# Paired weight folds on two row groups, fewer fold slots, and a leaner Pool prologue and accumulate path

A Trainium2 kernel in raw Bass, reviewed for correctness before it was run.

## The reference

~~~python
import numpy as np
import jax
import jax.numpy as jnp
def _softmax(x, axis=-1):
    return jax.nn.softmax(x, axis=axis)
def _gelu(x):
    return jax.nn.gelu(x, approximate=True)
def _silu(x):
    return jax.nn.silu(x)
def _sigmoid(x):
    return jax.nn.sigmoid(x)
def _layernorm(x, axis=-1, eps=1e-05):
    m = jnp.mean(x, axis=axis, keepdims=True)
    v = jnp.var(x, axis=axis, keepdims=True)
    return (x - m) / jnp.sqrt(v + eps)
def _scatter_add(tgt, idx, src, axis=0):
    return tgt.at[idx].add(src)
def _segment_sum(src, seg, n):
    return jax.ops.segment_sum(src, seg, n)
kernel_name = 'mk_xattn_ffn_d1_seqx_r8_81d914'
def setup_inputs(seed: int=0):
    np.random.seed(seed)
    _w = jnp.asarray
    def _rec_inputs():
        import jax
        import jax.numpy as jnp
        _rk = jax.random.key(seed)
        x = -0.0002928 + 1 * jax.random.normal(jax.random.fold_in(_rk, 1), (8, 56, 128), jnp.float32)
        _lenS = 56 - jax.random.randint(jax.random.fold_in(_rk, 7), (8,), 0, max(1, 56 // 4) + 1, jnp.int32)
        _lenS2 = 1500 - jax.random.randint(jax.random.fold_in(_rk, 8), (8,), 0, max(1, 1500 // 4) + 1, jnp.int32)
        _ctx_1024P = jax.random.normal(jax.random.fold_in(_rk, 11), (8, 16, 128), jnp.float32)
        _ctx_1024c = jax.random.dirichlet(jax.random.fold_in(_rk, 511), 0.3 * jnp.ones((16,), jnp.float32), (8, 1500))
        _ctx_1024t = jnp.einsum('bsk,bkd->bsd', _ctx_1024c, _ctx_1024P)
        _ctx_1024t = _ctx_1024t * jax.lax.rsqrt(jnp.mean(jnp.square(_ctx_1024t)) + 1e-12) * 0.953939
        ctx_1024 = -1.39393e-06 + 0.999914 * (_ctx_1024t + 0.3 * jax.random.normal(jax.random.fold_in(_rk, 611), (8, 1500, 128), jnp.float32))
        _validS = jnp.arange(56)[None, :] < _lenS[:, None]
        _validS2 = jnp.arange(1500)[None, :] < _lenS2[:, None]
        _causal = jnp.tril(jnp.ones((56, 56), dtype=bool))
        mask_BxS_ik0 = jnp.where(jnp.broadcast_to(_validS[:, :], (8, 56)), 0, 1).astype(jnp.int32)
        return (x, ctx_1024, mask_BxS_ik0)
    x, ctx_1024, mask_BxS_ik0 = _rec_inputs()
    def _L0_xattn_setup():
        import jax, jax.numpy as jnp
        import numpy as np
        HEADS = 16
        DIM_HEAD = 64
        SCALE = DIM_HEAD ** (-0.5)
        MASK_NEG = 1000000.0
        def _split_heads(t):
            b, n, _ = t.shape
            return t.reshape(b, n, HEADS, DIM_HEAD).transpose(0, 2, 1, 3)
        key = jax.random.key(seed)
        ks = jax.random.split(key, 6)
        B, N, M, D = (2, 256, 256, 128)
        inner = HEADS * DIM_HEAD
        x = jax.random.normal(ks[0], (B, N, D), dtype=jnp.float32)
        context = jax.random.normal(ks[1], (B, M, D), dtype=jnp.float32)
        mask = jax.random.randint(ks[2], (B, N), 0, 2, dtype=jnp.int32)
        Wq = jax.random.normal(ks[3], (D, inner), dtype=jnp.float32) * D ** (-0.5)
        Wkv = jax.random.normal(ks[4], (D, 2 * inner), dtype=jnp.float32) * D ** (-0.5)
        Wout = jax.random.normal(ks[5], (inner, D), dtype=jnp.float32) * inner ** (-0.5)
        bout = jnp.zeros((D,), dtype=jnp.float32)
        return {'x': x, 'context': context, 'mask': mask, 'Wq': Wq, 'Wkv': Wkv, 'Wout': Wout, 'bout': bout}
    _L0_xattn_all = _L0_xattn_setup()
    _L0_xattn_in = {k: v for k, v in _L0_xattn_all.items() if k in ('Wq', 'Wkv', 'Wout', 'bout')}
    del _L0_xattn_all
    def _L0_ffn_setup():
        import jax, jax.numpy as jnp
        import numpy as np
        NUM_EXPERTS = 8
        D_MODEL = 128
        D_FF = 512
        BATCH, SEQ = (2, 512)
        key = jax.random.key(seed)
        k_x, k_w1, k_w2 = jax.random.split(key, 3)
        x = jax.random.normal(k_x, (BATCH, SEQ, D_MODEL), dtype=jnp.float32)
        w1 = jax.random.normal(k_w1, (NUM_EXPERTS, D_MODEL, D_FF), dtype=jnp.float32) * (1.0 / np.sqrt(D_MODEL))
        b1 = jnp.zeros((NUM_EXPERTS, D_FF), dtype=jnp.float32)
        w2 = jax.random.normal(k_w2, (NUM_EXPERTS, D_FF, D_MODEL), dtype=jnp.float32) * (1.0 / np.sqrt(D_FF))
        b2 = jnp.zeros((NUM_EXPERTS, D_MODEL), dtype=jnp.float32)
        return {'x': x, 'w1': w1, 'b1': b1, 'w2': w2, 'b2': b2}
    _L0_ffn_all = _L0_ffn_setup()
    _L0_ffn_in = {k: v for k, v in _L0_ffn_all.items() if k in ('w1', 'b1', 'w2', 'b2')}
    del _L0_ffn_all
    return {'x': x, 'ctx_1024': ctx_1024, 'mask_BxS_ik0': mask_BxS_ik0, 'L0_xattn_Wq': _L0_xattn_in['Wq'], 'L0_xattn_Wkv': _L0_xattn_in['Wkv'], 'L0_xattn_Wout': _L0_xattn_in['Wout'], 'L0_xattn_bout': _L0_xattn_in['bout'], 'L0_ffn_w1': _L0_ffn_in['w1'], 'L0_ffn_b1': _L0_ffn_in['b1'], 'L0_ffn_w2': _L0_ffn_in['w2'], 'L0_ffn_b2': _L0_ffn_in['b2']}
def reference(x, ctx_1024, mask_BxS_ik0, L0_xattn_Wq, L0_xattn_Wkv, L0_xattn_Wout, L0_xattn_bout, L0_ffn_w1, L0_ffn_b1, L0_ffn_w2, L0_ffn_b2):
    import jax
    import jax.numpy as jnp
    def _L0_xattn_ref(x, context, mask, Wq, Wkv, Wout, bout):
        import jax, jax.numpy as jnp
        import numpy as np
        HEADS = 16
        DIM_HEAD = 64
        SCALE = DIM_HEAD ** (-0.5)
        MASK_NEG = 1000000.0
        def _split_heads(t):
            b, n, _ = t.shape
            return t.reshape(b, n, HEADS, DIM_HEAD).transpose(0, 2, 1, 3)
        kv = context @ Wkv
        k, v = jnp.split(kv, 2, axis=-1)
        q = x @ Wq
        q, k, v = (_split_heads(q), _split_heads(k), _split_heads(v))
        dots = jnp.einsum('bhnd,bhmd->bhnm', q, k) * SCALE
        dots = dots - (1.0 - mask.astype(jnp.float32))[:, None, :, None] * MASK_NEG
        attn = jax.nn.softmax(dots, axis=-1)
        out = jnp.einsum('bhnm,bhmd->bhnd', attn, v)
        b, h, n, d = out.shape
        out = out.transpose(0, 2, 1, 3).reshape(b, n, h * d)
        return out @ Wout + bout
    def _L0_ffn_ref(x, w1, b1, w2, b2):
        import jax, jax.numpy as jnp
        import numpy as np
        NUM_EXPERTS = 8
        D_MODEL = 128
        D_FF = 512
        BATCH, SEQ = (2, 512)
        B, S, D = x.shape
        E = w1.shape[0]
        T = B * S // E
        tokens = x.reshape(E, T, D)
        h = jnp.einsum('etd,edf->etf', tokens, w1) + b1[:, None, :]
        h = jax.nn.gelu(h)
        y = jnp.einsum('etf,efd->etd', h, w2) + b2[:, None, :]
        return y.reshape(B, S, D)
    x = x + _L0_xattn_ref(_layernorm(x, axis=-1), ctx_1024, mask_BxS_ik0, L0_xattn_Wq, L0_xattn_Wkv, L0_xattn_Wout, L0_xattn_bout)
    x = x + _L0_ffn_ref(_layernorm(x, axis=-1), L0_ffn_w1, L0_ffn_b1, L0_ffn_w2, L0_ffn_b2)
    return x
_drawn_inputs = setup_inputs
def setup_inputs(seed=0):
    import zlib
    import numpy as np
    out = dict(_drawn_inputs(seed))
    spreads = {'L0_xattn_bout': (0.0, 0.1), 'L0_ffn_b1': (0.0, 0.1), 'L0_ffn_b2': (0.0, 0.1)}
    factors = {}
    for name, (base, spread) in spreads.items():
        noise = np.random.default_rng([zlib.crc32(name.encode()), seed]).standard_normal(out[name].shape)
        drawn = base * np.exp(spread * noise) if base else spread * noise
        out[name] = jnp.asarray(drawn.astype(out[name].dtype))
    for name, factor in factors.items():
        out[name] = (out[name] * factor).astype(out[name].dtype)
    return out
~~~

## The kernel before

This version passed the check below.

Parts that the change does not touch are left out, as marked.

~~~python
from contextlib import ExitStack
import concourse.bass as bass
from concourse import mybir
F32 = mybir.dt.float32
F32R = mybir.dt.float32r
I32 = mybir.dt.int32
ALU = mybir.AluOpType
ACT = mybir.ActivationFunctionType
AX = mybir.AxisListType
HEADS = 16
DIM_HEAD = 64
SCALE = DIM_HEAD ** -0.5
MASK_NEG = 1000000.0
LN_EPS = 1e-5
GELU_CUBIC = 0.044715
GELU_SLOPE = 2.0 * (2.0 / 3.141592653589793) ** 0.5
P = 128
class Batch:
    def __init__(self, i, off):
        self.i, self.off, self.parity = i, off, off % 2
    def at(self, c, k):
        if self.i is None:
# ... lines 23 to 32 left out
class Tally:
# ... lines 34 to 43 left out
    def add(self):
        self.n += 1
        return self.value()
def wait(eng, sem, value):
    if not isinstance(value, int) or value > 0:
        eng.wait_ge(sem, value)
def xattn_ffn(nc, x_pairs, ctx, ctx_t, mask_q, wq_t, wk_t, wv_t, w_out, b_out, w1, b1_t, w2, b2, out):
    B, N, D = out.shape
    M = ctx.shape[1]
    E, _, FF = w1.shape
    TM = 12
    MT = M // TM
    Q = HEADS * N
    QT = Q // P
    CH = Q // 2
    KM = 3
    MC = M // KM
    PAIRS = B // 2
    ROUNDS = PAIRS - 1
    FT = FF // P
    HP = HEADS // 2
    TOK = 64
    RING, ACCS, LAST_DMA = 4, 3, 10
    assert D == P and MT * TM == M and QT * P == Q and MC * KM == M and E == B and ACCS < RING < LAST_DMA < TM
    CTXT_LO_AT, QK_LO_AT = [2, 6, 7], [2, 3]
    REFINE_AT, ATT_N_AT, Z_AT = (3, 3), (4, 3), (6, 2)
    QK_HI_AT = (0, 0)
    CTXT_HI_AT = [(0, 1), (0, 2), (1, 0)]
    MAX_AT = [
        [(1, 1), (1, 2), (2, 0), (2, 1), (2, 2), (3, 2), (4, 0), (4, 2), (5, 0), (5, 2), (6, 0),
         (6, 1), (6, 2), (7, 0), (8, 0), (8, 2), (9, 0), (9, 1), (9, 2), (10, 1), (10, 2)],
        [(1, 1), (1, 2), (2, 0), (2, 1), (2, 2), (3, 2), (4, 0), (4, 2), (5, 0), (5, 2), (6, 0),
         (6, 2), (7, 0), (7, 1), (8, 0), (8, 1), (8, 2), (9, 1), (9, 2), (10, 1), (10, 2)],
    ]
    SUM_AT, Y_AT, ZT_AT, HID_AT, OUT_AT = (3, 0), (5, 2), (7, 2), (8, 1), (11, 2)
    SUM_DRAINED = (3, 2)
    FOLD_AT = [(3, 0), (3, 1), (3, 2), (4, 0)]
    SHIFT_AT = (0, 1)
    SEEDED = TM - 2
    BEHIND = 2
    assert all(len(m) == QT * KM and SHIFT_AT < m[0] for m in MAX_AT)
    FIRST_JOBS = 2 + 2 * QT * KM + 2 + 4
    ROUND_JOBS = 2 * (QT * KM + 2 + 2) + 4
    with ExitStack() as stack:
        def sb(name, shape, dt=F32):
            return stack.enter_context(nc.sbuf_tensor(name, shape, dt))
        def sem(name):
            return stack.enter_context(nc.semaphore(name))
        ctx_sb = sb("ctx_sb", [P, 2, TM, D])
        ctxt_raw = sb("ctxt_raw", [P, M])
        ctxt_hi = sb("ctxt_hi", [P, 2, M], F32R)
        ctxt_lo = sb("ctxt_lo", [P, 2, M], F32R)
        qk = sb("qk", [P, B, Q])
        qk_hi = sb("qk_hi", [P, 2, Q], F32R)
        qk_lo = sb("qk_lo", [P, 2, Q], F32R)
        ex_first = sb("ex_first", [P, 2, ACCS, Q])
        ex_ring = sb("ex_ring", [P, RING, Q])
        shift_diag = sb("shift_diag", [P, QT, P], F32R)
        shift_row = sb("shift_row", [P, Q])
# ... lines 103 to 107 left out
        att_n = sb("att_n", [P, HEADS, P])
        wqk_raw = ex_first[:, :, :, :].rearrange("p u r q -> p (u r q)")[:, 0:2 * HP * P].rearrange("p (w j d) -> p w j d", w=2, j=HP)
        wvo_raw = att_n[:, :, :].rearrange("p (w j) d -> p w j d", w=2)
        w_qk = sb("w_qk", [P, HEADS, P])
        w_vo = sb("w_vo", [P, HEADS, P])
# ... lines 113 to 139 left out
        ps_s = stack.enter_context(nc.psum_tensor("ps_s", [P, 2, 2, 512], F32))
        ps_a = stack.enter_context(nc.psum_tensor("ps_a", [P, 2, 512], F32))
        ps_x = stack.enter_context(nc.psum_tensor("ps_x", [P, 2, 512], F32))
        x_in, wvo_in, small_in = sem("x_in"), sem("wvo_in"), sem("small_in")
        wqk_in = [sem("wqk_in_first_half"), sem("wqk_in_second_half")]
        ctxt_in, ffn_in, out_stored = sem("ctxt_in"), sem("ffn_in"), sem("out_stored")
        ctx_in = [sem("ctx_in_even"), sem("ctx_in_odd")]
        const_step, ident_ready = sem("const_step"), sem("ident_ready")
        fold_filled, fold_drained = sem("fold_filled"), sem("fold_drained")
        later_filled, later_drained = sem("later_filled"), sem("later_drained")
        xn_ready, qk_filled, qk_drained = sem("xn_ready"), sem("qk_filled"), sem("qk_drained")
        ctxt_hi_ready, ctxt_lo_ready = sem("ctxt_hi_ready"), sem("ctxt_lo_ready")
        qk_hi_ready, qk_lo_ready = sem("qk_hi_ready"), sem("qk_lo_ready")
        shift_ready, seeded = sem("shift_ready"), sem("seeded")
        scores_ready, ex_ready = sem("scores_ready"), sem("ex_ready")
        ex_summed, pv_done, att_ready = sem("ex_summed"), sem("pv_done"), sem("att_ready")
        job_ready, job_free = sem("job_ready"), sem("job_free")
        inv_ready, att_n_ready = sem("inv_ready"), sem("att_n_ready")
        var_ready, rstd_ready, z_ready = sem("var_ready"), sem("rstd_ready"), sem("z_ready")
        gelu_in_ready, gelu_exp_ready, gelu_ready = sem("gelu_in_ready"), sem("gelu_exp_ready"), sem("gelu_ready")
        gelu_capped, sigmoid_ready = sem("gelu_capped"), sem("sigmoid_ready")
        vec_step, act_step = sem("vec_step"), sem("act_step")
        add_may_go = sem("add_may_go")
        ex_added = [sem("ex_added_first"), sem("ex_added_second"), sem("ex_added_third")]
        ADDS = [sum(t % ACCS == j for t in range(ACCS, LAST_DMA + 1)) for j in range(ACCS)]
        DVE_SUMS = TM - 1 - LAST_DMA + ACCS - 1
        block = stack.enter_context(nc.Block())
        def ex(b, t):
            return ex_first[:, b.parity, t, :] if t < ACCS else ex_ring[:, (t - ACCS) % RING, :]
        def dma_added(eng, b, t):
            eng.wait_ge(ex_added[t % ACCS], b.at(16 * ADDS[t % ACCS], 16 * (t // ACCS)))
        def half(t):
            return t.rearrange("p (c q) -> p c q", c=2)
        def folded_heads(w, n):
            return w[:, :, :].rearrange("p (j r) d -> p r j d", r=2)[:, n % 2, 4 * (n // 2):4 * (n // 2) + 4, :]
        def tokens_of(first, end):
            return xn_t[:, first:end, :].rearrange("p i (e n) -> p (i e) n", e=2)[:, :, 0:N]
        def later_bank(h):
            return ps_a[:, h % 2, 0:(B - 2) * N].rearrange("p (b n) -> p b n", n=N)
        def new_jobs():
            return Tally(ROUND_JOBS, ROUNDS)
        @block.sync
        def _(sp):
            sp.dma_start(x_tok[:, :, :], x_pairs).then_inc(x_in, 16)
            for half_in, j in zip(wqk_in, (0, HP // 2)):
                for w, w_t in enumerate((wq_t, wk_t)):
                    sp.dma_start(wqk_raw[:, w, j:j + HP // 2], w_t[:, j:j + HP // 2]).then_inc(half_in, 16)
            def load_ctxt(b):
                n = b.at(1, 0)
                wait(sp, ctxt_lo_ready, b.at(KM, 0))
                sp.dma_start(ctxt_raw[:, :], ctx_t[bass.ds(n, 1), :, :].rearrange("a d m -> d (a m)")).then_inc(ctxt_in, 16)
            def load_ctx(b):
                n = b.at(1, 0)
                wait(sp, pv_done, b.at(TM, -TM))
                sp.dma_start(ctx_sb[0:MT, b.parity, :, :], ctx[bass.ds(n, 1), :, :].rearrange("a (t p) d -> p (a t) d", t=TM)).then_inc(ctx_in[b.parity], 16)
            def load_batch(b):
# ... lines 196 to 213 left out
            sp.dma_start(bout_sb[:, :], b_out).then_inc(small_in, 16)
            sp.dma_start(wvo_raw[:, 0], wv_t).then_inc(wvo_in, 16)
            sp.dma_start(wvo_raw[:, 1], w_out).then_inc(wvo_in, 16)
            load_ctx(Batch(None, 0))
            load_experts(0)
# ... lines 219 to 222 left out
                load_batch(Batch(i, 4))
                store_pair(i, i * ROUND_JOBS + FIRST_JOBS + ROUND_JOBS)
                load_experts(i + 1)
            load_batch(Batch(None, B - 1))
            store_pair(ROUNDS - 1, FIRST_JOBS + ROUNDS * ROUND_JOBS)
            load_experts(ROUNDS)
            for e, drained in enumerate((2 + 2 + 4, 2 + 2 + 4 + 2 + 4)):
                sp.wait_ge(job_free, FIRST_JOBS + ROUNDS * ROUND_JOBS + drained)
                store_batch(ROUNDS, e)
            sp.wait_ge(out_stored, 32 * PAIRS)
        @block.tensor
        def _(pe):
            jobs = new_jobs()
            def job():
                wait(pe, job_free, jobs.value(jobs.n - 1))
                bank = jobs.n % 2
                jobs.add()
                return ps_x[:, bank, :]
            def fold(bank, raw, n):
                j0, r = 4 * (n // 2), n % 2
                for j in range(j0, j0 + 4):
                    mm = nc.tensor.matmul(bank[:, (j - j0) * P:(j - j0 + 1) * P],
                                          raw[64 * r:64 * r + 64, 0, j, :], raw[64 * r:64 * r + 64, 1, j, :],
                                          start=True, stop=True)
                return mm
            def fold_qk(n):
                wait(pe, fold_drained, n - 1)
                pe.wait_ge(wqk_in[n // 2], 32)
                fold(ps_a[:, n % 2, :], wqk_raw, n).then_inc(fold_filled, 1)
            def fold_vo_job(n):
                bank = job()
                if n == 0:
                    pe.wait_ge(wvo_in, 32)
                fold(bank, wvo_raw, n).then_inc(job_ready, 1)
            def queries(bank, j):
                for k in range(4):
                    mm = nc.tensor.matmul(bank[:, k * 2 * N:(k + 1) * 2 * N].rearrange("p (b n) -> p b n", n=N),
                                          w_qk[:, 4 * j + k, :], tokens_of(0, 1), start=True, stop=True)
                mm.then_inc(qk_filled, 1)
            def later_queries(h):
                wait(pe, later_drained, h - 1)
                nc.tensor.matmul(later_bank(h), w_qk[:, h, :], tokens_of(1, PAIRS), start=True, stop=True).then_inc(later_filled, 1)
            def scores(b, t, between):
                u = b.parity
                seed = t >= 2
                if seed:
                    pe.wait_ge(seeded, b.at(SEEDED, t - 1))
                else:
                    wait(pe, ex_ready, b.at(TM, t - 1))
                if t == 0:
                    if b.i is None and b.off == 0:
                        pe.wait_ge(qk_drained, HEADS // 4)
                    pe.wait_ge(ctxt_lo_ready, b.at(KM, KM))
                    pe.wait_ge(qk_lo_ready, b.at(2, 2))
                rows = slice(t * MT, (t + 1) * MT)
                chunks = [slice(c * CH, (c + 1) * CH) for c in range(2)]
                dst = [ps_s[0:MT, t % 2, c, 0:CH] for c in range(2)]
                for n, (a, q) in enumerate([(ctxt_hi, qk_hi), (ctxt_hi, qk_lo), (ctxt_lo, qk_hi)]):
                    if n == 2:
                        between()
                    for c in range(2):
                        mm = nc.tensor.matmul(dst[c], a[:, u, rows], q[:, u, chunks[c]], start=(n == 0 and not seed),
                                              stop=(n == 2 and seed), skip_group_check=seed)
                if b.i is None and b.off == 0 and t == 0:
                    for h in range(HEADS - BEHIND, HEADS):
                        later_queries(h)
                if not seed:
                    pe.wait_ge(shift_ready, b.at(1, 1))
                    for c in range(2):
                        mm = shift_rows(dst[c], MT, c, start=False)
                mm.then_inc(scores_ready, 1)
            def shift_rows(dst, rows, c, start):
                diag = shift_diag[:, :, :].rearrange("p t q -> p (t q)")
                return nc.tensor.matmul(dst, ones_r[:, 0:rows], diag[:, c * CH:(c + 1) * CH], start=start, stop=True)
            def probs_ctx(b, t, between=None):
                u = b.parity
                pe.wait_ge(ex_ready, b.at(TM, t + 1))
                if t == 0:
                    pe.wait_ge(ctx_in[b.parity], b.at_every_other(16, 16))
                    wait(pe, att_ready, b.at(1, 0))
                    if b.i is None and b.off == 0:
                        pe.wait_ge(later_drained, HEADS)
                for c in range(2):
                    if c == 1 and between is not None:
                        between()
                    mm = nc.tensor.matmul(ps_a[:, c, 0:CH], ctx_sb[0:MT, u, t, :], ex(b, t)[0:MT, c * CH:(c + 1) * CH],
                                          start=(t == 0), stop=(t == TM - 1))
                mm.then_inc(pv_done, 1)
            def max_job(b, k, t):
                bank = job()
                u = b.parity
                nc.tensor.matmul(bank[:, 0:MC], qk_hi[:, u, t * P:(t + 1) * P], ctxt_hi[:, u, k * MC:(k + 1) * MC],
                                 start=True, stop=True).then_inc(job_ready, 1)
            def sum_jobs(b):
                pe.wait_ge(ex_summed, b.at(DVE_SUMS, DVE_SUMS))
                for c in range(2):
                    nc.tensor.matmul(job()[:, 0:CH], ones[0:MT, :], ex_first[0:MT, b.parity, ACCS - 1, c * CH:(c + 1) * CH],
                                     start=True, stop=True).then_inc(job_ready, 1)
            def y_job(pair):
                bank = job()
                for h in range(HEADS):
                    if h == 0:
                        pe.wait_ge(att_n_ready, 1 + (pair.at_pair(1, 2) if pair.half is None else B - 1 + pair.half))
                    if h == HP and pair.half == 1:
                        pe.wait_ge(att_n_ready, 1 + B + 1)
                    mm = nc.tensor.matmul(bank[pair.tokens(), 0:D], att_n[:, h, pair.tokens()], w_vo[:, h, :],
                                          start=(h == 0), stop=(h == HEADS - 1))
                mm.then_inc(job_ready, 1)
            zt_drained = [None]
            def zt_job(pair):
                bank = job()
                pe.wait_ge(z_ready, pair.at_pair(1))
                tokens = pair.tokens()
                nc.tensor.transpose(bank[:, tokens], z[tokens, :], ident[tokens, tokens]).then_inc(job_ready, 1)
                zt_drained[0] = jobs.value()
            def hidden_job(pair):
                bank = job()
                pe.wait_ge(job_free, zt_drained[0])
                pe.wait_ge(ffn_in, pair.at_pair(1, 48))
                for e in pair.experts():
                    for f in range(FT):
                        g = e * FT + f
                        mm = nc.tensor.matmul(bank[:, g * TOK:(g + 1) * TOK], w1_sb[:, e, f * P:(f + 1) * P],
                                              z_t[:, e * TOK:(e + 1) * TOK], start=True, stop=True)
                mm.then_inc(job_ready, 1)
            def out_job(pair):
                bank = job()
                pe.wait_ge(gelu_ready, pair.at_pair(1))
                for e in pair.experts():
                    for f in range(FT):
                        mm = nc.tensor.matmul(bank[e * TOK:(e + 1) * TOK, 0:D], hid[:, e * FT + f, :], w2_sb[:, e, f, :],
                                              start=(f == 0), stop=(f == FT - 1))
                mm.then_inc(job_ready, 1)
            def iteration(b, prepare=True, pair=None):
                def jobs_at(at):
                    if at == SHIFT_AT:
                        for c in range(2):
                            shift_rows(job()[:, 0:CH], P, c, start=True).then_inc(job_ready, 1)
                    if b.off == 0 and at in FOLD_AT:
                        fold_vo_job(FOLD_AT.index(at))
                    if b.off > 0 and at == SUM_AT:
                        sum_jobs(b.later(-1))
                    if prepare and at in MAX_AT[b.parity]:
                        k, t = divmod(MAX_AT[b.parity].index(at), QT)
                        if t == 0:
                            pe.wait_ge(ctxt_hi_ready, b.later(1).at(KM, k + 1))
                        if (k, t) == (0, 0):
                            pe.wait_ge(qk_hi_ready, b.later(1).at(1, 0))
                        max_job(b.later(1), k, t)
                    if pair is not None:
                        for place, do in ((Y_AT, y_job), (ZT_AT, zt_job), (HID_AT, hidden_job), (OUT_AT, out_job)):
                            if at == place:
                                do(pair)
                for t in range(TM):
                    scores(b, t, lambda: jobs_at((t, 0)))
                    jobs_at((t, 1))
                    if t >= 2:
                        probs_ctx(b, t - 2, lambda: jobs_at((t, 2)))
                    elif b.off > 0:
                        probs_ctx(b.later(-1), TM - 2 + t, lambda: jobs_at((t, 2)))
                    else:
                        jobs_at((t, 2))
            def xnt_job(first, end, step):
                bank = job()
                pe.wait_ge(xn_ready, step)
                for i in range(first, end):
                    mm = nc.tensor.transpose(bank[:, (i - first) * P:(i - first + 1) * P], xn_tok[:, i, :], ident[:, :])
                mm.then_inc(job_ready, 1)
            def keep_clock(n):
                for _ in range(n):
                    nc.tensor.matmul(ps_s[:, 1, 1, 0:P], ones[:, :], ones[:, :], start=True, stop=True)
            first = Batch(None, 0)
            pe.wait_ge(vec_step, 1)
            keep_clock(10)
            fold_qk(0)
            fold_qk(1)
            pe.wait_ge(ident_ready, 1)
            xnt_job(0, 1, 1)
            pe.wait_ge(job_free, jobs.value())
            maxima = 0
            def next_max():
                nonlocal maxima
                t, k = divmod(maxima, KM)
                pe.wait_ge(qk_drained, -(-(t + 1) * P // (4 * N)))
                pe.wait_ge(ctxt_hi_ready, k + 1)
                max_job(first, k, t)
                maxima += 1
            def first_queries(j):
                if j % 2 == 0:
                    pe.wait_ge(fold_drained, j + 2)
                queries(ps_s[:, j // 2, j % 2, :], j)
            first_queries(0)
            first_queries(1)
            xnt_job(1, PAIRS, 2)
            xnt_jobs = jobs.value()
            for n in (2, 3):
                fold_qk(n)
                next_max()
            next_max()
            for j in (2, 3):
                first_queries(j)
                next_max()
            pe.wait_ge(job_free, xnt_jobs)
            for h in range(HEADS):
                next_max()
                if h < HEADS - BEHIND:
                    later_queries(h)
            assert maxima == QT * KM
            iteration(Batch(None, 0))
            with pe.Fori(0, ROUNDS) as i:
                jobs.enter(i)
                iteration(Batch(i, 1))
                iteration(Batch(i, 2), pair=Pair(i))
            jobs.leave()
            last = Batch(None, B - 1)
            iteration(last, prepare=False, pair=Pair(None, ROUNDS, half=0))
            for t in range(TM - 2, TM):
# ... lines 440 to 450 left out
        def _(act):
# ... lines 452 to 473 left out
            def att_out(b):
                act.wait_ge(pv_done, b.at(TM, TM))
                act.wait_ge(att_n_ready, b.at(1, 1))
                nc.scalar.copy(half(att[:, :]), ps_a[:, :, 0:CH]).then_inc(att_ready, 1)
            def inverse_sums(b):
                act.wait_ge(att_n_ready, b.at(1, 1))
                logs = []
                def logarithm(c):
                    n = jobs.n
                    jobs.add()
                    act.wait_ge(job_ready, jobs.value(n + 1))
                    nc.scalar.activation(log_sum[:, c * CH:(c + 1) * CH], ps_x[:, n % 2, 0:CH], ACT.Ln).then_inc(act_step, 1)
                    logs.append(steps.add())
                def inverse(c):
                    cols = slice(c * CH, (c + 1) * CH)
                    act.wait_ge(act_step, logs[c])
                    nc.scalar.activation(inv_sum[:, cols], log_sum[:, cols], ACT.Exp, scale=-1.0).then_inc(inv_ready, 1)
                logarithm(0)
                if b.off == B - 1:
# ... lines 493 to 497 left out
                inverse(1)
            def inverse_std(rows, first, end, value):
                act.wait_ge(var_ready, value)
                nc.scalar.activation(logv[rows, first:end], veps[rows, first:end], ACT.Ln).then_inc(act_step, 1)
                act.wait_ge(act_step, steps.add())
                nc.scalar.activation(rstd0[rows, first:end], logv[rows, first:end], ACT.Exp, scale=-0.5).then_inc(rstd_ready, 1)
            def gelu_exp(pair):
                act.wait_ge(gelu_in_ready, pair.at_pair(1))
                g = pair.tokens(2 * FT)
                nc.scalar.activation(hid_e[:, g, :], hid_u[:, g, :], ACT.Exp, scale=-GELU_SLOPE).then_inc(gelu_exp_ready, 1)
            def gelu_sigmoid(pair):
# ... lines 509 to 512 left out
                nc.scalar.activation(hid_u[:, g, :], hid_e[:, g, :], ACT.Exp, scale=-1.0).then_inc(sigmoid_ready, 1)
            def iteration(b, prepare=True, pair=None):
                for t in range(TM):
                    if t == 0:
# ... lines 517 to 534 left out
            def drain_fold(n):
                act.wait_ge(fold_filled, n + 1)
                nc.scalar.copy(folded_heads(w_qk, n), ps_a[:, n % 2, :].rearrange("p (j d) -> p j d", d=P)).then_inc(fold_drained, 1)
            def drain_queries(j):
                act.wait_ge(qk_filled, j + 1)
                src = ps_s[:, j // 2, j % 2, 0:8 * N].rearrange("p (k e n) -> p k e n", k=4, e=2)
                cols = slice(j * 4 * N, (j + 1) * 4 * N)
                nc.scalar.copy(qk_hi[:, 0, cols].rearrange("p (k n) -> p k n", n=N), src[:, :, 0, :])
                nc.scalar.copy(qk[:, 0:2, cols].rearrange("p e (k n) -> p k e n", n=N), src).then_inc(qk_drained, 1)
            def drain_later_queries(h):
                act.wait_ge(later_filled, h + 1)
# ... lines 546 to 578 left out
        def _(dve):
# ... lines 580 to 582 left out
            def step(ins):
                ins.then_inc(vec_step, 1)
                dve.wait_ge(vec_step, steps.add())
            def filled():
                n = jobs.n
                dve.wait_ge(job_ready, jobs.value(n + 1))
                jobs.add()
                return ps_x[:, n % 2, :]
            def add_to_sum(b, n):
# ... lines 592 to 598 left out
                else:
                    j = n - (TM - 1 - LAST_DMA)
                    dma_added(dve, b, max(s for s in range(LAST_DMA + 1) if s % ACCS == j))
                    part = ex_first[0:MT, b.parity, j, :]
                wait(dve, ex_summed, b.at(DVE_SUMS, n))
                nc.vector.tensor_tensor(dst, dst, part, ALU.add).then_inc(ex_summed, 1)
            def max_part(k, t):
                nc.vector.tensor_reduce(chunk_max[:, k, t:t + 1], filled()[:, 0:MC], AX.X, ALU.max).then_inc(job_free, 1)
            def shifts(b):
                dve.wait_ge(job_free, jobs.value())
# ... lines 609 to 620 left out
            def qk_hi_part(b):
                wait(dve, scores_ready, b.at(TM, -TM))
                nc.vector.tensor_copy(qk_hi[:, b.parity, :], b.pick(qk)).then_inc(qk_hi_ready, 1)
            def drain_sum(b, c):
                bank = filled()
                cols = slice(c * CH, (c + 1) * CH)
                dve.wait_ge(inv_ready, b.at(2, c + 1))
                nc.vector.tensor_tensor(log_sum[:, cols], bank[:, 0:CH], inv_sum[:, cols], ALU.mult).then_inc(job_free, 1)
                drained[0] = jobs.value()
            def refine_inverse(first=0, end=HEADS):
# ... lines 631 to 634 left out
            def normalise_att(b, first=0, end=HEADS):
                cols = slice(first * N, end * N)
                dve.wait_ge(att_ready, b.at(1, 1))
                nc.vector.tensor_tensor(att_n[:, first:end, TOK * b.parity:TOK * b.parity + N],
                                        att[:, cols].rearrange("p (h n) -> p h n", n=N),
                                        inv_sum[:, cols].rearrange("p (h n) -> p h n", n=N), ALU.mult).then_inc(att_n_ready, 1)
            def refine_rstd(rows, first, end, value):
                c = slice(first, end)
                dve.wait_ge(rstd_ready, value)
# ... lines 644 to 647 left out
            def residual(pair):
                r = pair.tokens()
                bank = filled()
                nc.vector.tensor_tensor(x1[r, :], bank[r, 0:D], pair.pick(x_tok)[r], ALU.add).then_inc(job_free, 1)
                dve.wait_ge(job_free, jobs.value())
                step(nc.vector.bn_stats(stats[r, 0, :], x1[r, :]))
# ... lines 654 to 660 left out
            def z_transposed(pair):
                r = pair.tokens()
                nc.vector.tensor_copy(z_t[:, r], filled()[:, r]).then_inc(job_free, 1)
            def hidden(pair):
                bank = filled().rearrange("p (g n) -> p g n", n=TOK)
                n = 2 * FT
                g = pair.tokens(n)
                b1 = b1_sb[:, pair.off * n:(pair.off + 1) * n] if pair.i is None else b1_sb[:, bass.ds(pair.i * n, n)]
                nc.vector.tensor_tensor(hid[:, g, :], bank[:, g, :], b1.unsqueeze(2).to_broadcast([P, n, TOK])[:, g, :],
                                        ALU.add).then_inc(job_free, 1)
                dve.wait_ge(job_free, jobs.value())
# ... lines 672 to 680 left out
                dve.wait_ge(sigmoid_ready, pair.at_pair(1))
                g = pair.tokens(2 * FT)
                nc.vector.tensor_tensor(hid[:, g, :], hid[:, g, :], hid_u[:, g, :], ALU.mult).then_inc(gelu_ready, 1)
            def output(pair):
                r = pair.tokens()
                nc.vector.tensor_tensor(out_sb[r, :], filled()[r, 0:D], x2[r, :], ALU.add).then_inc(job_free, 1)
            def folded(n):
                nc.vector.tensor_copy(folded_heads(w_vo, n), filled().rearrange("p (j d) -> p j d", d=P)).then_inc(job_free, 1)
            def xn_transposed(first, end):
                nc.vector.tensor_copy(xn_t[:, first:end, :].rearrange("p i n -> p (i n)"),
                                      filled()[:, 0:(end - first) * P]).then_inc(job_free, 1)
            def iteration(b, prepare=True, pair=None):
                def drain(at):
                    if at == SHIFT_AT:
                        wait(dve, seeded, b.at(SEEDED, 0))
                        for c in range(2):
                            nc.vector.tensor_copy(shift_row[:, c * CH:(c + 1) * CH], filled()[:, 0:CH]).then_inc(job_free, 1)
                    if b.off == 0 and at in FOLD_AT:
                        folded(FOLD_AT.index(at))
                    if b.off > 0 and at == SUM_DRAINED:
                        for c in range(2):
                            drain_sum(b.later(-1), c)
                    if prepare and at in MAX_AT[b.parity]:
                        max_part(*divmod(MAX_AT[b.parity].index(at), QT))
                    if pair is not None:
                        if at == Y_AT:
                            residual(pair)
                        if at == ZT_AT:
                            z_transposed(pair)
                        if at == HID_AT:
                            hidden(pair)
                        if at == OUT_AT:
                            output(pair)
                def between(at):
                    if prepare and at == QK_HI_AT:
                        qk_hi_part(b.later(1))
                    if prepare and at in CTXT_HI_AT:
                        ctxt_hi_chunk(b.later(1), CTXT_HI_AT.index(at))
                    if b.off > 0 and at == REFINE_AT:
                        refine_inverse()
# ... lines 721 to 791 left out
            for c in range(2):
                drain_sum(last, c)
                refine_inverse(c * HP, (c + 1) * HP)
                normalise_att(last, c * HP, (c + 1) * HP)
            pair = Pair(None, ROUNDS, half=1)
            residual(pair)
# ... lines 798 to 802 left out
            output(pair)
        @block.gpsimd
        def _(pool):
            def qk_lo_chunk(b, c):
                if b.i is None and b.off == 0:
                    pool.wait_ge(qk_drained, 2 * (c + 1))
                else:
                    pool.wait_ge(qk_hi_ready, b.at(1, 0))
                cols = slice(c * CH, (c + 1) * CH)
                nc.gpsimd.tensor_tensor(qk_lo[:, b.parity, cols], b.pick(qk)[:, cols], qk_hi[:, b.parity, cols].bitcast(F32),
                                        ALU.subtract).then_inc(qk_lo_ready, 1)
            def ctxt_lo_chunk(b, k):
                pool.wait_ge(ctxt_hi_ready, b.at(KM, k + 1))
                cols = slice(k * MC, (k + 1) * MC)
                nc.gpsimd.tensor_tensor(ctxt_lo[:, b.parity, cols], ctxt_raw[:, cols], ctxt_hi[:, b.parity, cols].bitcast(F32),
                                        ALU.subtract).then_inc(ctxt_lo_ready, 1)
            def add_by_dma(b, t):
                pool.wait_ge(ex_ready, b.at(TM, t + 1))
                if t < 2 * ACCS:
                    pool.wait_ge(pv_done, b.at(TM, t % ACCS + 1))
                else:
                    dma_added(pool, b, t - ACCS)
                pool.sem_inc(add_may_go, 1)
                pool.dma_start(ex_first[:, b.parity, t % ACCS, :], ex(b, t), accum_op=ALU.add).then_inc(ex_added[t % ACCS], 16)
            def iteration(b, prepare=True):
                for t in range(TM):
                    if ACCS < t <= LAST_DMA + 1:
                        add_by_dma(b, t - 1)
                    if b.off == 0 and t == FOLD_AT[-1][0] + 2:
                        pool.wait_ge(job_free, FIRST_JOBS - sum(at > FOLD_AT[-1] for at in MAX_AT[0]))
                        nc.gpsimd.memset(att_n[:, :, :], 0.0).then_inc(att_n_ready, 1)
                    if prepare and t in QK_LO_AT:
                        qk_lo_chunk(b.later(1), QK_LO_AT.index(t))
                    if prepare and t in CTXT_LO_AT:
                        ctxt_lo_chunk(b.later(1), CTXT_LO_AT.index(t))
            nc.gpsimd.memset(ident[:, :], 0.0).then_inc(const_step, 1)
            pool.wait_ge(const_step, 1)
            nc.gpsimd.affine_select(out=ident[:, :], in_=ident[:, :], compare_op=ALU.not_equal, fill=1.0, base=0,
                                    pattern=[[-1, P]], channel_multiplier=1).then_inc(ident_ready, 1)
            nc.gpsimd.memset(ex_first[:, :, :, :].rearrange("p u r q -> p (u r q)")[:, 2 * HP * P:], 0.0)
            nc.gpsimd.memset(ex_ring[:, :, :], 0.0)
            for k in range(KM):
                ctxt_lo_chunk(Batch(None, 0), k)
            for c in range(2):
                qk_lo_chunk(Batch(None, 0), c)
            iteration(Batch(None, 0))
            with pool.Fori(0, ROUNDS) as i:
                iteration(Batch(i, 1))
                iteration(Batch(i, 2))
            iteration(Batch(None, B - 1), prepare=False)
class Pair:
    def __init__(self, i, off=0, half=None):
        self.i, self.off, self.half = i, off, half
    def at_pair(self, k, c=1):
        later = 1 if self.half == 1 and c == 1 else 0
        return c * (self.off + k) + later if self.i is None else self.i * c + c * (self.off + k)
    def pick(self, t):
        return t[:, self.off, :] if self.i is None else t[:, bass.ds(self.i + self.off, 1), :].rearrange("p a d -> p (a d)")
    def tokens(self, width=P):
        return slice(0, width) if self.half is None else slice(self.half * width // 2, (self.half + 1) * width // 2)
    def experts(self):
        return (0, 1) if self.half is None else (self.half,)
def kernel(x, ctx_1024, mask_BxS_ik0, L0_xattn_Wq, L0_xattn_Wkv, L0_xattn_Wout, L0_xattn_bout,
           L0_ffn_w1, L0_ffn_b1, L0_ffn_w2, L0_ffn_b2):
# ... lines 867 to 872 left out
    B, N, D = x.shape
# ... lines 874 to 876 left out
    mask_q = np.tile(mask, (1, HEADS)).reshape(B, -1, P).transpose(2, 0, 1).reshape(P, -1)
# ... lines 878 to 891 left out
    args = [nc.dram_tensor(k, a.shape, mybir.dt.from_np(a.dtype), kind="ExternalInput").ap() for k, a in arrays.items()]
    out = nc.dram_tensor("out_y", (B, N, D), F32, kind="ExternalOutput").ap()
# ... lines 894 to 897 left out
~~~

## The change

The 64-row weight folds are issued in pairs, alternating row group 0–63 and row group 64–127 into two PSUM banks, so that neighbouring matmuls can overlap in the array. The value/output folds then need two places in the first iteration instead of four. On Pool, the two start-up memsets of the exponential buffers are dropped. The unused semaphore `add_may_go` gives way to a wait on a constant that has long been set.

~~~diff
--- before.py
+++ after.py
@@ -76,9 +76,9 @@
          (6, 2), (7, 0), (7, 1), (8, 0), (8, 1), (8, 2), (9, 1), (9, 2), (10, 1), (10, 2)],
     ]
     SUM_AT, Y_AT, ZT_AT, HID_AT, OUT_AT = (3, 0), (5, 2), (7, 2), (8, 1), (11, 2)
     SUM_DRAINED = (3, 2)
-    FOLD_AT = [(3, 0), (3, 1), (3, 2), (4, 0)]
+    FOLD_AT = [(3, 0), (3, 2)]
     SHIFT_AT = (0, 1)
     SEEDED = TM - 2
     BEHIND = 2
     assert all(len(m) == QT * KM and SHIFT_AT < m[0] for m in MAX_AT)
@@ -158,9 +158,8 @@
         var_ready, rstd_ready, z_ready = sem("var_ready"), sem("rstd_ready"), sem("z_ready")
         gelu_in_ready, gelu_exp_ready, gelu_ready = sem("gelu_in_ready"), sem("gelu_exp_ready"), sem("gelu_ready")
         gelu_capped, sigmoid_ready = sem("gelu_capped"), sem("sigmoid_ready")
         vec_step, act_step = sem("vec_step"), sem("act_step")
-        add_may_go = sem("add_may_go")
         ex_added = [sem("ex_added_first"), sem("ex_added_second"), sem("ex_added_third")]
         ADDS = [sum(t % ACCS == j for t in range(ACCS, LAST_DMA + 1)) for j in range(ACCS)]
         DVE_SUMS = TM - 1 - LAST_DMA + ACCS - 1
         block = stack.enter_context(nc.Block())
@@ -237,24 +236,26 @@
                 wait(pe, job_free, jobs.value(jobs.n - 1))
                 bank = jobs.n % 2
                 jobs.add()
                 return ps_x[:, bank, :]
-            def fold(bank, raw, n):
-                j0, r = 4 * (n // 2), n % 2
-                for j in range(j0, j0 + 4):
-                    mm = nc.tensor.matmul(bank[:, (j - j0) * P:(j - j0 + 1) * P],
-                                          raw[64 * r:64 * r + 64, 0, j, :], raw[64 * r:64 * r + 64, 1, j, :],
-                                          start=True, stop=True)
-                return mm
-            def fold_qk(n):
-                wait(pe, fold_drained, n - 1)
-                pe.wait_ge(wqk_in[n // 2], 32)
-                fold(ps_a[:, n % 2, :], wqk_raw, n).then_inc(fold_filled, 1)
-            def fold_vo_job(n):
-                bank = job()
-                if n == 0:
+            def fold_pair(banks, raw, m, filled):
+                for j in range(4):
+                    cols = slice(j * P, (j + 1) * P)
+                    for r, bank in enumerate(banks):
+                        rows = slice(64 * r, 64 * r + 64)
+                        mm = nc.tensor.matmul(bank[:, cols], raw[rows, 0, 4 * m + j, :], raw[rows, 1, 4 * m + j, :],
+                                              start=True, stop=True)
+                        if j == 3:
+                            mm.then_inc(filled, 1)
+            def fold_qk(m):
+                wait(pe, fold_drained, 2 * m)
+                pe.wait_ge(wqk_in[m], 32)
+                fold_pair([ps_a[:, 0, :], ps_a[:, 1, :]], wqk_raw, m, fold_filled)
+            def fold_vo_jobs(m):
+                banks = [job(), job()]
+                if m == 0:
                     pe.wait_ge(wvo_in, 32)
-                fold(bank, wvo_raw, n).then_inc(job_ready, 1)
+                fold_pair(banks, wvo_raw, m, job_ready)
             def queries(bank, j):
                 for k in range(4):
                     mm = nc.tensor.matmul(bank[:, k * 2 * N:(k + 1) * 2 * N].rearrange("p (b n) -> p b n", n=N),
                                           w_qk[:, 4 * j + k, :], tokens_of(0, 1), start=True, stop=True)
@@ -358,9 +359,9 @@
                     if at == SHIFT_AT:
                         for c in range(2):
                             shift_rows(job()[:, 0:CH], P, c, start=True).then_inc(job_ready, 1)
                     if b.off == 0 and at in FOLD_AT:
-                        fold_vo_job(FOLD_AT.index(at))
+                        fold_vo_jobs(FOLD_AT.index(at))
                     if b.off > 0 and at == SUM_AT:
                         sum_jobs(b.later(-1))
                     if prepare and at in MAX_AT[b.parity]:
                         k, t = divmod(MAX_AT[b.parity].index(at), QT)
@@ -394,9 +395,8 @@
             first = Batch(None, 0)
             pe.wait_ge(vec_step, 1)
             keep_clock(10)
             fold_qk(0)
-            fold_qk(1)
             pe.wait_ge(ident_ready, 1)
             xnt_job(0, 1, 1)
             pe.wait_ge(job_free, jobs.value())
             maxima = 0
@@ -414,12 +414,11 @@
             first_queries(0)
             first_queries(1)
             xnt_job(1, PAIRS, 2)
             xnt_jobs = jobs.value()
-            for n in (2, 3):
-                fold_qk(n)
+            fold_qk(1)
+            for _ in range(3):
                 next_max()
-            next_max()
             for j in (2, 3):
                 first_queries(j)
                 next_max()
             pe.wait_ge(job_free, xnt_jobs)
@@ -695,9 +694,10 @@
                         wait(dve, seeded, b.at(SEEDED, 0))
                         for c in range(2):
                             nc.vector.tensor_copy(shift_row[:, c * CH:(c + 1) * CH], filled()[:, 0:CH]).then_inc(job_free, 1)
                     if b.off == 0 and at in FOLD_AT:
-                        folded(FOLD_AT.index(at))
+                        for r in range(2):
+                            folded(2 * FOLD_AT.index(at) + r)
                     if b.off > 0 and at == SUM_DRAINED:
                         for c in range(2):
                             drain_sum(b.later(-1), c)
                     if prepare and at in MAX_AT[b.parity]:
@@ -821,9 +821,9 @@
                 if t < 2 * ACCS:
                     pool.wait_ge(pv_done, b.at(TM, t % ACCS + 1))
                 else:
                     dma_added(pool, b, t - ACCS)
-                pool.sem_inc(add_may_go, 1)
+                pool.wait_ge(const_step, 1)
                 pool.dma_start(ex_first[:, b.parity, t % ACCS, :], ex(b, t), accum_op=ALU.add).then_inc(ex_added[t % ACCS], 16)
             def iteration(b, prepare=True):
                 for t in range(TM):
                     if ACCS < t <= LAST_DMA + 1:
@@ -838,10 +838,8 @@
             nc.gpsimd.memset(ident[:, :], 0.0).then_inc(const_step, 1)
             pool.wait_ge(const_step, 1)
             nc.gpsimd.affine_select(out=ident[:, :], in_=ident[:, :], compare_op=ALU.not_equal, fill=1.0, base=0,
                                     pattern=[[-1, P]], channel_multiplier=1).then_inc(ident_ready, 1)
-            nc.gpsimd.memset(ex_first[:, :, :, :].rearrange("p u r q -> p (u r q)")[:, 2 * HP * P:], 0.0)
-            nc.gpsimd.memset(ex_ring[:, :, :], 0.0)
             for k in range(KM):
                 ctxt_lo_chunk(Batch(None, 0), k)
             for c in range(2):
                 qk_lo_chunk(Batch(None, 0), c)
~~~

## The check

The check is the build for the chip, then a run in the instruction-level simulator with its race detector on. The run must end, and the outputs must be finite and agree with the reference within bounds. The ways it can end:

A. it passes
B. a data race: two accesses to the same memory (SBUF, PSUM or DRAM) that nothing orders, a PSUM bank conflict among them
C. a semaphore race: a wait that different increments can meet, or an increment or clear that is not ordered with a wait and can change what the wait sees
D. deadlock or hang: instructions wait on each other for ever, whether the build finds the cycle, the simulator stops, or the run times out
E. NaN or inf turns up in an output or on the way
F. wrong values: finite, but they differ from the reference by more than the check allows
G. a read of memory that was never written or still holds another tile's data, or an access out of bounds
H. the build refuses the kernel: no space, an operand or instruction that the hardware rules do not allow, or a check of the builder such as low-precision accumulation
I. the chip stops the program with an error

## The review, before the run

**Fold pairing, query/key side.** `fold_pair` writes bank r from rows 64r..64r+63 and head column 4m+j. The old code used `j0 = 4 * (n // 2)` and `r = n % 2`, so n = 2m + r, which is what `folded_heads` and `drain_fold(n)` still assume.
- `fold_filled` rises after (j=3, r=0) and again after (j=3, r=1), four times in all. Each increment follows the last write of its own bank.
- `fold_qk(1)` waits for `fold_drained` 2, so both `ps_a` banks are empty. `first_queries(0)` already needed that value.
- `wqk_in[m]` at 32 covers the two loads of each half.
- `later_queries` reuses `ps_a` only after `first_queries(2)` has waited for `fold_drained` 4.

**Row groups.** The Trainium skill's PSUM page forbids two row tiles writing one bank at the same time. Here the two row groups always write different banks. Every matmul has `start=True, stop=True` on its own columns, so no partial sum can be lost.

**Fold pairing, value side.** `banks = [job(), job()]` takes both waits before any matmul. If the pair starts at job n, the second wait needs jobs 0..n-1 free. Those are earlier jobs, which the vector engine drains without needing this pair, so there is no cycle. DVE may read the first bank while PE finishes the second, but these are different banks. At (3,2) both engines order the work as two folds, then the maximum.

**Counts.**
- The prologue has 3 + 2 + 16 = 21 maxima, so `assert maxima == QT * KM` holds.
- The first pass has 2 transposes, 21 maxima, 2 shift jobs, 4 folds and 21 maxima. That is 50, equal to `FIRST_JOBS`.
- Pool's gate before clearing `att_n` moves from t=6 to t=5. Its value is 50 − 15 = 35.
- Through (3,2) the jobs are 2 + 21 + 2 + 5 + 4 + 1 = 35, so every fold has read `wvo_raw` before the memset. Reaching 35 needs only first-chunk maxima (index 5 < 7), and nothing Pool issues later.

**`const_step`.** In the visible code its one increment is the `ident` memset, and it stays at 1, so the new wait is always met. `ex_ready` and `pv_done` (or `dma_added`) still stand ahead of the DMA. Nothing visible ever waited on `add_may_go`.

**Removed memsets: the place to trust least.** MT = 1500 / 12 = 125, while `add_by_dma` moves all 128 partitions of `ex(b, t)` into all 128 partitions of `ex_first`.
- The `wqk_raw` alias initialises only the first 2048 of 5376 columns of `ex_first`. It gives `ex_ring` nothing.
- If the scalar engine writes the exponentials only on rows 0..124, rows 125..127 of `ex_ring` are never written. The first add (batch 0, t=3) would then read NaN there and add it to `ex_first`.
- The scalar engine's lines are not shown, so those rows cannot be proved written. One hint the other way is that `shift_row` is filled on all P partitions.
- Every visible consumer cuts the rows off. `probs_ctx` uses `ex(b, t)[0:MT, ...]`, `sum_jobs` uses `ex_first[0:MT, ...]` with `ones[0:MT, :]`, and `add_to_sum` uses `ex_first[0:MT, b.parity, j, :]`.
- The DMA add works per partition, so NaN in rows 125..127 stays there and cannot reach the output. The remaining risk is a simulator that objects to the DMA's own read or result.

**Ordering without the memsets.** They signalled no semaphore, so no wait counted on them. Rows 0..124 are written by the scalar engine before use (`ex_ready`). The folds' reads of the aliased region precede those writes through `fold_drained` and `scores_ready`.

**Numerics.** The products are the same fp32 products with the same contraction of 64. Only the issue order changes.

Chances: A 0.46, B 0.03, C 0.02, D 0.02, E 0.19, F 0.02, G 0.23, H 0.02, I 0.01.

Forecast: A

## The result

The version read memory that it had not written, or went out of bounds.

~~~text
RuntimeError: Attempt to read data for sbuf tensor ex_ring (id: 14) accessed memory that's partially uninitialized
~~~

## Why

**The fault.** The change deletes these two start-up lines on Pool:

`nc.gpsimd.memset(ex_first[:, :, :, :].rearrange("p u r q -> p (u r q)")[:, 2 * HP * P:], 0.0)`
`nc.gpsimd.memset(ex_ring[:, :, :], 0.0)`

It keeps a reader that takes every partition:

`pool.dma_start(ex_first[:, b.parity, t % ACCS, :], ex(b, t), accum_op=ALU.add)`

`ex(b, t)` slices no partitions, so for t ≥ 3 the source is all 128 rows of one `ex_ring` slot. A key tile has only MT = 1500 / 12 = 125 rows. The scores go to `ps_s[0:MT, t % 2, c, 0:CH]`. The visible compute readers also stop at `0:MT`.

The lines where the scalar engine writes the exponentials are left out. If they also write 125 rows, rows 125 to 127 of `ex_ring` had only the memset as a writer. Without it, 3 of the 128 rows the DMA reads were never written. This fits the message "accessed memory that's partially uninitialized" for `ex_ring`.

**Order of events.** `ACCS < t <= LAST_DMA + 1` lets Pool call `add_by_dma(b, t - 1)` from t = 4. The first call is therefore batch 0 with t = 3, whose source is slot (3 − 3) % 4 = 0 of `ex_ring`. `ex_ready` and `pv_done` hold it back until the tile's exponentials exist. No wait can supply rows that nobody writes. Of the lines shown, this is the first in code order that meets the fault.

**The other buffer.** The weight load aliased as `wqk_raw` fills all partitions of the first 2·8·128 = 2048 columns of `ex_first`. One slot is Q = 16·56 = 896 columns. Slots 0 and 1 of parity 0 (columns 0 to 1791) are covered. Slot 2 is covered only to column 2047, and parity 1 (from column 2688) not at all. An accumulating DMA also reads its destination, so, if the scalar engine writes 125 rows there too, `ex_first` has the same gap, first met at the add of t = 5 (slot 2 of parity 0).

**Repair (not run).** No repaired version is shown. The smallest one the evidence supports is to restore both memsets, with which the earlier version passed. That gives the otherwise unwritten parts of the extra rows defined zeros, which really initialises what the DMA reads and does not merely mute the check. Restoring only the `ex_ring` line would answer the printed message but would leave any gap in `ex_first`. Alternatively, both sides of the DMA could be cut to `0:MT`. No run shows that form, and it changes how the DMA is split over the engines.

**Not involved, by reading.** `fold_pair`, the two-entry `FOLD_AT`, the regrouped maxima and the swap of `add_may_go` for a `const_step` wait initialise and uninitialise nothing in `ex_ring`. The run stopped at this fault, so it does not show that these parts pass.

**Not settled.** The message names the tensor, not the instruction, the rows or the batch. The scalar engine's write range and part of `add_to_sum` are left out. Whether the checker would also refuse the accumulate's read of `ex_first` is not shown.

## On a chip

By the lines shown, probably no harm: rows 125 to 127 would hold leftover bytes, the add would stay in those partitions, and the visible matmul and vector readers stop at `0:MT`. This rests on the code; nothing shown ran on a chip.

## The review in hindsight

The review named the right lines, worked out 125 against 128 rows and 2048 against 5376 columns, and called the place the least trusted. It still forecast A, with 0.23 on G.

The step that went wrong is "Every visible consumer cuts the rows off": it leaves out the DMA and tests whether garbage can reach the output. The later remark, "The remaining risk is a simulator that objects to the DMA's own read or result.", named what happened but was given too little weight. The check also asks whether any instruction reads unwritten bytes, and the DMA is itself such an instruction, with `ex(b, t)` unsliced. Harmlessness downstream could not close that suspicion.

The hint taken from `shift_row` being filled on all partitions was weak, since the score matmuls shown write `ps_s[0:MT, ...]`. The deleted `ex_ring[:, :, :]` memset was the only visible write that covered all 128 rows of that buffer. The scalar engine's lines are left out, so certainty was not available, but E and G together (0.42) should have outweighed A, with G ahead because the read comes before any spread of NaN.

## What to carry to other kernels

When a change removes an initialising memset, list every reader of the buffer with its full partition and column range, DMAs included, and compare each with the ranges the remaining writers cover. A read of unwritten padding can fail the check, as here, even if no later instruction uses the result. For an accumulating DMA, count the destination as a read too. Look hardest where the tile has fewer rows than the buffer, such as 125 of 128.
